# A change to a kernel

A Trainium2 kernel in Tile for eight cores. Each change is traced through the code before it is run; then its result is given, and at the end why.

## The inputs

From the reference program:

~~~python
kernel_name = 'mk_sandwich_d1_jaxref_r8_477394'
~~~

The reference program's inputs, by name, type and shape, before any split over the cores:

~~~text
L0_attn_x: bfloat16 [1, 2048, 256]
L0_attn_w_qkv: bfloat16 [256, 768]
L0_attn_w_o: bfloat16 [256, 256]
L0_ffn_ln_w: bfloat16 [256]
L0_ffn_ff_ln_w: bfloat16 [256]
L0_ffn_wq: bfloat16 [256, 2048]
L0_ffn_wk: bfloat16 [256, 512]
L0_ffn_wv: bfloat16 [256, 512]
L0_ffn_wo: bfloat16 [2048, 256]
L0_ffn_gate_w: bfloat16 [256, 8]
L0_ffn_w1: bfloat16 [8, 256, 896]
L0_ffn_w3: bfloat16 [8, 256, 896]
L0_ffn_w2: bfloat16 [8, 896, 256]
~~~

## The kernel

This version passes the check below. Lines that stand in the diff are not repeated here, as marked.

~~~python
import numpy as np
import concourse.bass as bass
import concourse.tile as tile
from concourse import mybir, masks
from concourse.kernels.custom_comms.mesh import tile_mesh_allgather_device
FP = mybir.dt.float32
BF = mybir.dt.bfloat16
HF = mybir.dt.float16
AF = mybir.ActivationFunctionType
# ... lines 10 to 16 stand in the diff
    pos = (8 * np.arange(256)[None, :] + np.arange(8)[:, None]).astype(np.float32)
    inv1 = (1.0 / 10000.0 ** (np.arange(0, 16, 2, dtype=np.float32) / 16)).astype(np.float32)
    f1 = inv1[(np.arange(128) % 16) % 8]
    a1 = (pos[:, None, :] * f1[None, :, None]).astype(np.float32)
    sgn1 = np.ones(128, np.float32)
    t1 = np.stack([np.cos(a1), np.sin(a1)], axis=2)
    inv2 = (1000000.0 ** (-np.arange(0, 128, 2, dtype=np.float32) / 128)).astype(np.float32)
    f2 = inv2[np.arange(128) % 64]
    a2 = (pos[:, None, :] * f2[None, :, None]).astype(np.float32)
    sg = np.where(np.arange(128) < 64, 1.0, -1.0).astype(np.float32)[None, :, None]
    t2 = np.stack([np.cos(a2), np.sin(a2) * sg], axis=2)
    r = np.arange(128) // 16
    ik = np.arange(128) % 16
    m = np.zeros((8, 128, 16), np.float32)
# ... lines 31 to 37 stand in the diff
def kernel(tc, ins, outs):
    nc = tc.nc
    out = outs[0]
    t1, t2, mk, hm = _tables()
    t1d = nc.inline_tensor(np.ascontiguousarray(t1.reshape(8, 128, 512)), name="rope1_tab")
# ... lines 43 to 48 stand in the diff
        work = st.enter_context(tc.tile_pool(name="work", bufs=2))
        wpool = st.enter_context(tc.tile_pool(name="wts", bufs=1))
        dram = st.enter_context(tc.tile_pool(name="dram", bufs=1, space=bass.MemoryType.DRAM))
        pacc = st.enter_context(tc.tile_pool(name="pacc", bufs=1, space=bass.MemoryType.PSUM))
        ps = st.enter_context(tc.tile_pool(name="ps", bufs=3, space=bass.MemoryType.PSUM))
        TAG = dict(K1r="A", QT="A", K1="B", wo2="B", wq2r="C", w2_6="C", qx="D", w13_7="D", V1="E", w2_7="E",
                   wq2="F", w13_6="F")
        def kt_(shape, dt, name):
            return const.tile(shape, dt, name=name, tag=TAG.get(name, name))
        def pst(shape, dt=FP, name="m"):
            return ps.tile(shape, dt, name=name, tag="S")
        k1src = dram.tile([128, 512], HF, name="k1src")
        k1all = dram.tile([8, 128, 512], HF, name="k1all")
        v1src = dram.tile([16, 16, 272], HF, name="v1src")
        v1all = dram.tile([8, 16, 16, 272], HF, name="v1all")
        gsrc = [dram.tile([2, 32768], HF, name=f"g2src{g}") for g in range(4)]
        gall = [dram.tile([2, 8, 32768], HF, name=f"g2all{g}") for g in range(4)]
        osrc = dram.tile([256, 256], BF, name="osrc")
        oall = dram.tile([8, 256, 256], BF, name="oall")
        cc = st.enter_context(tc.collective(replica_groups=GROUPS, sems=7,
                              shared_outs=[k1all[:], v1all[:]] + [g[:] for g in gall] + [oall[:]]))
        sems = list(cc.sems)
        def bcast(i, dst, src, pattern):
            return cc.remote_dma_broadcast_einops(dst, src, remote_sem=sems[i], repeat=pattern)
        def arrive(i, inc, dst):
            cc.wait_inc(sems[i], inc, acquire=[dst])
        pid = nc.sync.partition_id()
        xo = kt_([128, 2, 256], BF, "xo")
        xv = ins["L0_attn_x"][0, :, :].rearrange("(t p c) d -> p t (c d)", p=128, c=8)
        nc.sync.dma_start(out=xo[:], in_=xv[:, :, bass.ds(pid * 256, 256)])
        wqkv = kt_([128, 2, 768], BF, "wqkv")
        nc.scalar.dma_start(out=wqkv[:], in_=ins["L0_attn_w_qkv"][:, :].rearrange("(k p) n -> p k n", p=128))
        rt1 = kt_([128, 2, 256], FP, "rt1")
        nc.sync.dma_start(out=rt1[:], in_=t1d[bass.ds(pid, 1), :, :].rearrange("o p (a i) -> p (o a) i", a=2))
        hmt = kt_([128, 8], FP, "hmt")
# ... lines 84 to 89 stand in the diff
        masks.make_identity(nc, identf[:])
        ones = kt_([128, 1], BF, "ones")
        nc.vector.memset(ones[:], 1.0)
        shift = kt_([128, 1], FP, "shift")
        nc.vector.memset(shift[:], L2_SHIFT)
        mhalf = kt_([128, 2], FP, "mhalf")
        nc.gpsimd.memset(mhalf[:], -0.5)
        def bn(src, mv):
            s6 = work.tile([128, 6], FP, name="s6")
            nc.vector.bn_stats(out=s6[:], in_=src)
            nc.vector.bn_aggr(out=mv, in_=s6[:])
        def rsqrt(var_ap, nm):
            n = var_ap.shape[1]
            t = work.tile([128, n], FP, name="rv")
            nc.gpsimd.tensor_scalar(t[:], var_ap, 1e-5, None, OP.add)
            r = work.tile([128, n], FP, name=f"rs_{nm}")
            nc.gpsimd.tensor_tensor(r[:], t[:], mhalf[:, 0:n], OP.pow)
            return r
        wrot = kt_([128, 2, 512], BF, "wrot")
        w4 = wqkv[:, :, 0:512].rearrange("p k (h two j) -> p k h two j", two=2, j=8)
        r4 = wrot[:].rearrange("p k (h two j) -> p k h two j", two=2, j=8)
        for k in range(2):
            nc.vector.tensor_scalar(r4[:, k, :, 0, :], w4[:, k, :, 1, :], -1.0, None, OP.mult)
            nc.gpsimd.tensor_copy(r4[:, k, :, 1, :], w4[:, k, :, 0, :])
        xn = kt_([128, 2, 256], HF, "xn")
        mv = work.tile([128, 2, 2], FP, name="mva")
        for t in range(2):
            bn(xo[:, t, :], mv[:, t, :])
        r = rsqrt(mv[:, :, 1], "a")
        for t in range(2):
            nc.vector.tensor_scalar(xn[:, t, :], xo[:, t, :], mv[:, t, 0:1], r[:, t:t + 1], OP.subtract, OP.mult)
        def transpose4(src, nm, scale=None):
            p = pst([128, 2, 256], HF, "tp")
            for k in range(2):
                for t in range(2):
                    nc.tensor.transpose(p[:, k, t * 128:(t + 1) * 128], src[:, t, k * 128:(k + 1) * 128], ident[:])
            dst = kt_([128, 2, 256], HF, nm)
            if scale is None:
                nc.vector.tensor_copy(dst[:], p[:])
            else:
                for k in range(2):
                    nc.vector.tensor_scalar(dst[:, k, :], p[:, k, :], scale[:, k:k + 1], None, OP.mult)
            return dst
        xnT = transpose4(xn, "xnT")
        def proj1(col0, nm):
            pp = pst([128, 2, 2, 256], FP, "pp")
            for (i, w) in enumerate((wqkv, wrot)):
                for m in range(2):
                    for k in range(2):
                        nc.tensor.matmul(pp[:, i, m, :], lhsT=w[:, k, col0 + m * 128: col0 + (m + 1) * 128],
                                         rhs=xnT[:, k, :], start=(k == 0), stop=(k == 1))
            a = work.tile([128, 2, 256], HF, name="ra")
            b = work.tile([128, 2, 256], HF, name="rb")
            nc.vector.tensor_tensor(a[:], pp[:, 0, :, :], rt1[:, 0:1, :].to_broadcast([128, 2, 256]), OP.mult)
            nc.vector.tensor_tensor(b[:], pp[:, 1, :, :], rt1[:, 1:2, :].to_broadcast([128, 2, 256]), OP.mult)
            o = kt_([128, 2, 256], HF, nm)
            nc.vector.tensor_tensor(o[:], a[:], b[:], OP.add)
            return o
        kT = proj1(256, "kT1")
        nc.sync.dma_start(out=k1src[:], in_=kT[:].rearrange("p m i -> p (m i)"))
        ik = bcast(0, k1all[:].flatten(), k1src[:].flatten(), "R c -> S (R c)")
        vaug = kt_([128, 2, 16, 17], HF, "vaug")
        nc.vector.memset(vaug[:, :, :, 16:17], 1.0)
        pv = pst([128, 2, 256], FP, "pv")
        for t in range(2):
            for k in range(2):
                nc.tensor.matmul(pv[:, t, :], lhsT=xnT[:, k, t * 128:(t + 1) * 128], rhs=wqkv[:, k, 512:768],
                                 start=(k == 0), stop=(k == 1))
        nc.scalar.copy(vaug[:, :, :, 0:16], pv[:].rearrange("p t (h d) -> p t h d", d=16))
        for t in range(2):
            nc.scalar.dma_start(out=v1src[:, t * 8:(t + 1) * 8, :].rearrange("i k c -> k i c"),
                                in_=vaug[:, t, :, :].rearrange("p h c -> p (h c)"))
        iv = bcast(1, v1all[:].flatten(), v1src[:].flatten(), "R c -> S (R c)")
        qT = proj1(0, "qT1")
        qx = kt_([128, 2, 8, 256], HF, "qx")
        for m in range(2):
            for h in range(8):
                nc.vector.tensor_scalar(qx[:, m, h, :], qT[:, m, :], hmt[:, h:h + 1], None, OP.mult)
        arrive(0, ik, k1all[:])
        K1r = kt_([128, 8, 512], HF, "K1r")
        nc.sync.dma_start(out=K1r[:], in_=k1all[:].rearrange("r p c -> p r c"))
        K1 = kt_([128, 2, 16, 8, 16], HF, "K1")
        for m in range(2):
            nc.vector.tensor_copy(K1[:, m, :, :, :].rearrange("p k r i -> p r k i"),
                                  K1r[:, :, m * 256:(m + 1) * 256].rearrange("p r (k i) -> p r k i", i=16))
# ... lines 175 to 205 stand in the diff
        O1 = [pacc.tile([128, 16, 17], FP, name=f"o1_{b}", tag=f"acc{b}") for b in range(2)]
        chunks = [(kt, hc) for kt in range(16) for hc in range(4)]
        Ss, Ps = {}, {}
        def qk1(n):
            kt, hc = chunks[n]
            m, q0 = hc // 2, 16 * kt
            S = pst([128, 4, 256], FP, "S1")
            for j in range(2):
                h = (hc % 2) * 4 + 2 * j
                nc.tensor.matmul(S[:, 2 * j:2 * j + 2, q0:256],
                                 lhsT=K1[:, m, kt, :, :].rearrange("p r i -> p (r i)"),
                                 rhs=qx[:, m, h:h + 2, q0:256], start=True, stop=False, skip_group_check=True)
            for j in range(2):
                nc.tensor.matmul(S[:, 2 * j:2 * j + 2, q0:q0 + 16], lhsT=ident[:], rhs=mask[:],
                                 start=False, stop=True, skip_group_check=True)
            Ss[n] = S
        def ex1(n):
            kt, hc = chunks[n]
            q0, b0 = 16 * kt, (0 if kt < 8 else 1)
            P = work.tile([128, 4, 256], BF, name="P", tag="P", bufs=4)
            if q0 > b0 * 128:
                nc.gpsimd.memset(P[:, :, b0 * 128:q0], 0.0)
            nc.scalar.activation(P[:, :, q0:256], Ss.pop(n)[:, :, q0:256], AF.Exp, scale=0.25)
            Ps[n] = P
        def av1(n):
            kt, hc = chunks[n]
            b0 = 0 if kt < 8 else 1
            P = Ps.pop(n)
            for hh in range(4):
                h = hc * 4 + hh
                for b in range(b0, 2):
                    nc.tensor.matmul(O1[b][:, h, :], lhsT=P[:, hh, b * 128:(b + 1) * 128],
                                     rhs=V1[:, kt, h * 17:(h + 1) * 17],
                                     start=(kt == 0 and h == 0), stop=(kt == (7 if b == 0 else 15) and h == 15),
                                     skip_group_check=True)
        def pipeline(n, qk, ex, av, ahead=3, lag=1, after=None):
            for i in range(min(ahead, n)):
                qk(i)
            for i in range(n):
                ex(i)
                if i + ahead < n:
                    qk(i + ahead)
                if i >= lag:
                    av(i - lag)
                    if after:
                        after(i - lag)
            for i in range(max(0, n - lag), n):
                av(i)
# ... lines 254 to 259 stand in the diff
            for k in range(2):
                for c in range(n):
                    nc.gpsimd.tensor_copy(
                        dst[:, k, c * 512:(c + 1) * 512].rearrange("p (h two j) -> p h two j", two=2, j=64),
                        src[:, k, c * 512:(c + 1) * 512].rearrange("p (h j two) -> p h two j", two=2, j=64))
        lnf = kt_([128, 2], FP, "lnf")
        nc.vector.tensor_copy(lnf[:], lnw[:])
        fff = kt_([128, 2], FP, "fff")
        nc.vector.tensor_copy(fff[:], ffw[:])
        gwf = kt_([128, 2, 8], FP, "gwf")
        nc.vector.tensor_copy(gwf[:], gw[:])
        at = kt_([128, 2, 256], HF, "at")
        for b in range(2):
            rl = work.tile([128, 16], FP, name="rl1")
# ... lines 274 to 279 stand in the diff
        hb = kt_([128, 2, 256], HF, "hb")
        po = pst([128, 2, 256], FP, "po")
        mvb = work.tile([128, 2, 2], FP, name="mvb")
        for t in range(2):
            for k in range(2):
                nc.tensor.matmul(po[:, t, :], lhsT=atT[:, k, t * 128:(t + 1) * 128], rhs=wo1[:, k, :],
# ... lines 286 to 298 stand in the diff
        r3 = rsqrt(ms[:], "d")
        r23 = work.tile([128, 2], FP, name="r23")
        nc.gpsimd.tensor_tensor(r23[:], r2[:], r3[:], OP.mult)
        for t in range(2):
# ... lines 303 to 310 stand in the diff
                for k in range(2):
                    nc.tensor.matmul(p[:, j, :], lhsT=w[:, k, (h0_ + j) * 128:(h0_ + j + 1) * 128], rhs=hT[:, k, :],
                                     start=(k == 0), stop=(k == 1))
            a = work.tile([128, 2, 256], HF, name="ra")
            b = work.tile([128, 2, 256], HF, name="rb")
            nc.vector.tensor_tensor(a[:, 0:n, :], p[:, 0:n, :], rt2[:, 0:1, :].to_broadcast([128, n, 256]), OP.mult)
            for (lo, hi) in ((0, 64), (64, 0)):
                nc.vector.tensor_tensor(b[lo:lo + 64, 0:n, :], p[hi:hi + 64, 0:n, :],
                                        rt2[hi:hi + 64, 1:2, :].to_broadcast([64, n, 256]), OP.mult)
            nc.vector.tensor_tensor(dst, a[:, 0:n, :], b[:, 0:n, :], OP.add)
        v2 = kt_([128, 2, 512], HF, "v2")
        kT2 = kt_([128, 4, 256], HF, "kT2")
        QT = kt_([128, 16, 256], HF, "QT")
        gin = []
        for g in range(4):
            if g % 2 == 0:
                rope2(kT2[:, g:g + 2, :], wk2, g, 2)
            nc.sync.dma_start(out=gsrc[g][0, :].rearrange("(p i) -> p i", p=128), in_=kT2[:, g, :])
            if g == 0:
                for t in range(2):
                    pv2 = pst([128, 512], FP, "pv2")
                    for k in range(2):
                        nc.tensor.matmul(pv2[:], lhsT=hT[:, k, t * 128:(t + 1) * 128], rhs=wv2[:, k, :],
                                         start=(k == 0), stop=(k == 1))
                    nc.scalar.copy(v2[:, t, :], pv2[:])
            vd = gsrc[g][1, :].rearrange("(i k c) -> i k c", i=16, k=16)
            for t in range(2):
                nc.sync.dma_start(out=vd[:, t * 8:(t + 1) * 8, :].rearrange("i k c -> k i c"),
                                  in_=v2[:, t, g * 128:(g + 1) * 128])
            gin.append(bcast(2 + g, gall[g][:], gsrc[g][:], "R a c -> S a R c"))
# ... lines 341 to 353 stand in the diff
            nc.sync.dma_start(out=V2[:].rearrange("p k c -> p (k c)"),
                              in_=gall[g][1, :, :].rearrange("r (i x) -> (r i) x", i=16))
            K2 = work.tile([128, 16, 8, 16], HF, name="K2", tag="K2")
            nc.vector.tensor_copy(K2[:].rearrange("p k r i -> p r k i"),
                                  K2r[:].rearrange("p r (k i) -> p r k i", i=16))
            KV[g] = (K2, V2)
        def qk2(n):
            g, kt = divmod(n, 16)
            if kt == 0:
                load_kv(g)
            q0 = 16 * kt
            S = pst([128, 4, 256], FP, "S2")
            for j in range(2):
                nc.tensor.matmul(S[:, 2 * j:2 * j + 2, q0:256],
                                 lhsT=KV[g][0][:, kt, :, :].rearrange("p r i -> p (r i)"),
                                 rhs=QT[:, 4 * g + 2 * j:4 * g + 2 * j + 2, q0:256],
                                 start=True, stop=False, skip_group_check=True)
            for j in range(2):
# ... lines 372 to 379 stand in the diff
            q0 = 16 * kt
            P = work.tile([128, 4, 256], BF, name="P2", tag="P", bufs=4)
            nc.scalar.activation(P[:, :, q0:256], Ss.pop(n)[:, :, q0:256], AF.Exp, scale=scale2, bias=shift[:])
            Ps[n] = P
            if kt == 0:
                acc[g] = (work.tile([128, 4, 256], BF, name="aL", tag="aL"),
                          work.tile([128, 4, 256], BF, name="aP", tag="aP"))
            aL, aP = acc[g]
            if kt == 1:
                P0 = Ps[n - 1]
                nc.vector.tensor_tensor(aL[:, :, 16:256], P0[:, :, 16:256], P[:, :, 16:256], OP.add)
                nc.vector.tensor_copy(aL[:, :, 0:16], P0[:, :, 0:16])
            elif kt == POOL_KT[0]:
                nc.gpsimd.memset(aP[:, :, 0:q0], 0.0)
                nc.gpsimd.tensor_copy(aP[:, :, q0:256], P[:, :, q0:256])
            elif kt in POOL_KT:
                nc.gpsimd.tensor_tensor(aP[:, :, q0:256], aP[:, :, q0:256], P[:, :, q0:256], OP.add)
# ... lines 397 to 402 stand in the diff
            if kt == 0:
                O2[g] = [pacc.tile([128, 2, 256], FP, name=f"o2_{b}", tag=f"acc{b}") for b in range(2)]
            P = Ps.pop(n)
            for j in range(2):
                nc.tensor.matmul(O2[g][j][:, :, q0:256], lhsT=KV[g][1][:, kt, :], rhs=P[:, 2 * j:2 * j + 2, q0:256],
                                 start=(kt == 0), stop=(kt == 15), skip_group_check=True)
            if kt < 15:
                return
            aL, aP = acc[g]
            pl = pst([128, 2, 4], FP, "pl")
            for t in range(2):
                for h in range(4):
                    for (i, a) in enumerate((aL, aP)):
                        nc.tensor.matmul(pl[:, t, h:h + 1], lhsT=a[:, h, t * 128:(t + 1) * 128], rhs=ones[:],
# ... lines 417 to 425 stand in the diff
                    nc.tensor.matmul(pw[:, h, :], lhsT=OT[:, h, t * 128:(t + 1) * 128], rhs=wo2[:, 4 * g + h, :],
                                     start=True, stop=True)
                for h in range(4):
                    nc.vector.scalar_tensor_tensor(xp[:, t, :], pw[:, h, :], rl[:, t, h:h + 1], xp[:, t, :],
                                                   OP.mult, OP.add)
# ... lines 431 to 510 stand in the diff
            bn(xp[:, t, :], mvf[:, t, :])
        r = rsqrt(mvf[:, :, 1], "f")
        for t in range(2):
            yf = work.tile([128, 256], FP, name="yf")
            nc.vector.tensor_scalar(yf[:], xp[:, t, :], mvf[:, t, 0:1], r[:, t:t + 1], OP.subtract, OP.mult)
            nc.vector.tensor_tensor(ob[:, t, :], yf[:], x1[:, t, :], OP.add)
        nc.sync.dma_start(out=osrc[:].rearrange("(t p) d -> p t d", p=128), in_=ob[:])
        io = bcast(6, oall[:].flatten(), osrc[:].flatten(), "R c -> S (R c)")
        arrive(6, io, oall[:])
        nc.sync.dma_start(out=out[0, :, :].rearrange("(i c) d -> c i d", c=8), in_=oall[:])
~~~

## The check

Each version is built for the chip and then run in the instruction-level simulator with its race detector on. The run must end, and the outputs must be finite and agree with the reference within bounds. A version can fail by a data race, a semaphore race, a deadlock, NaN or inf, wrong values, a read of memory that it has not written, or a refusal by the build. The simulator fills memory that was never written with NaN and refuses most reads of bytes that still belong to an earlier tile. Tile gives a tile its slot at its first write; tiles of one tag take their slots in the order in which the code first writes them, while other ready work may be reordered; a deadlock over slots is found when the kernel is built. The race detector takes semaphore waits and drains, with what follows from them, as order. Queue order serves between TensorE's matmuls and transposes, except in the row-tile case below; on another engine it does not order a compute instruction's write after an earlier compute instruction's read, whatever the distance. It also counts as data races, when nothing orders them, two engines on one PSUM bank and 32-partition quadrant, reads included; two matmuls from different row tiles of one tiling mode into one bank and quadrant; and two Pool instructions in which different Q7 cores both read or both write the same 16 partitions, the cores being counted from each operand's start partition. A wait on an engine's compute instruction covers its earlier compute instructions. Most reads of SBUF or PSUM bytes last written under another tensor's name are refused, padding included.

## Change 1, to the kernel above

~~~diff
--- before.py
+++ after.py
@@ -10,7 +10,9 @@
 OP = mybir.AluOpType
 GROUPS = [list(range(8))]
 T, D = 2048, 256
-L2_SHIFT = -24.0
+L2_SHIFT = -20.0
+L_LO, L_HI = 1e-28, 1e35
+S1_MAX = 220.0
 def input_shard_spec():
     return {}
 def _tables():
@@ -31,7 +33,7 @@
     for c in range(8):
         iq = np.arange(16)[None, :]
         ok = (ik[:, None] < iq) | ((ik[:, None] == iq) & (r[:, None] <= c))
-        m[c] = np.where(ok, 0.0, -30000.0)
+        m[c] = np.where(ok, 0.0, -60000.0)
     hm = (np.arange(128)[:, None] // 16 == np.arange(8)[None, :]).astype(np.float32)
     m = np.stack([m, m], axis=2)
     return t1.astype(np.float32), t2.astype(np.float32), m, hm
@@ -43,6 +45,11 @@
     t2d = nc.inline_tensor(np.ascontiguousarray(t2.reshape(8, 128, 512)), name="rope2_tab")
     mkd = nc.inline_tensor(np.ascontiguousarray(mk.astype(np.float16)), name="mask_tab")
     hmd = nc.inline_tensor(np.ascontiguousarray(hm), name="hm_tab")
+    kg = (128 * np.arange(8)[:, None, None] + np.arange(8)[None, :, None] + 8 * np.arange(16)[None, None, :]).reshape(-1)
+    kgd = nc.inline_tensor(np.ascontiguousarray(np.broadcast_to(kg, (128, 1024)).astype(np.float16)), name="key_tab")
+    qg = (8 * (np.arange(128)[None, :, None, None] + 128 * np.arange(2)[None, None, :, None])
+          + np.arange(8)[:, None, None, None] - 1024 * np.arange(2)[None, None, None, :])
+    qgd = nc.inline_tensor(np.ascontiguousarray(qg.astype(np.float32).reshape(8, 128, 4)), name="query_tab")
     from contextlib import ExitStack
     with ExitStack() as st:
         const = st.enter_context(tc.tile_pool(name="const", bufs=1))
@@ -84,6 +91,8 @@
         nc.scalar.dma_start(out=hmt[:], in_=hmd[:, :])
         mask = kt_([128, 2, 16], HF, "mask")
         nc.sync.dma_start(out=mask[:], in_=mkd[bass.ds(pid, 1), :, :, :].rearrange("o p a i -> p (o a) i"))
+        qgt = kt_([128, 4], FP, "qgt")
+        nc.sync.dma_start(out=qgt[:], in_=qgd[bass.ds(pid, 1), :, :].rearrange("o p a -> p (o a)"))
         ident = kt_([128, 128], HF, "ident")
         masks.make_identity(nc, ident[:])
         identf = kt_([128, 128], FP, "identf")
@@ -175,31 +184,37 @@
         arrive(1, iv, v1all[:])
         V1 = kt_([128, 16, 272], HF, "V1")
         nc.sync.dma_start(out=V1[:], in_=v1all[:].rearrange("r i k c -> (r i) k c"))
+        def gated(dst, flat1):
+            nc.vector.tensor_copy(flat1, V1[:, 0, 0:1])
+        def load_gated(tile_, one, in_):
+            gated(tile_, one)
+            nc.sync.dma_start(out=tile_, in_=in_)
         wo1 = kt_([128, 2, 256], BF, "wo1")
-        nc.sync.dma_start(out=wo1[:], in_=ins["L0_attn_w_o"][:, :].rearrange("(k p) n -> p k n", p=128))
+        load_gated(wo1[:], wo1[:, 0, 0:1], ins["L0_attn_w_o"][:, :].rearrange("(k p) n -> p k n", p=128))
         rt2 = kt_([128, 2, 256], FP, "rt2")
-        nc.sync.dma_start(out=rt2[:], in_=t2d[bass.ds(pid, 1), :, :].rearrange("o p (a i) -> p (o a) i", a=2))
+        load_gated(rt2[:], rt2[:, 0, 0:1], t2d[bass.ds(pid, 1), :, :].rearrange("o p (a i) -> p (o a) i", a=2))
         lnw = kt_([128, 2], BF, "lnw")
         ffw = kt_([128, 2], BF, "ffw")
         with nc.allow_non_contiguous_dma(reason="tiny"):
-            nc.sync.dma_start(out=lnw[:], in_=ins["L0_ffn_ln_w"][:].rearrange("(k p) -> p k", p=128))
-            nc.sync.dma_start(out=ffw[:], in_=ins["L0_ffn_ff_ln_w"][:].rearrange("(k p) -> p k", p=128))
+            load_gated(lnw[:], lnw[:, 0:1], ins["L0_ffn_ln_w"][:].rearrange("(k p) -> p k", p=128))
+            load_gated(ffw[:], ffw[:, 0:1], ins["L0_ffn_ff_ln_w"][:].rearrange("(k p) -> p k", p=128))
         wk2r = kt_([128, 2, 512], BF, "wk2r")
-        nc.sync.dma_start(out=wk2r[:], in_=ins["L0_ffn_wk"][:, :].rearrange("(k p) n -> p k n", p=128))
+        load_gated(wk2r[:], wk2r[:, 0, 0:1], ins["L0_ffn_wk"][:, :].rearrange("(k p) n -> p k n", p=128))
         wv2 = kt_([128, 2, 512], BF, "wv2")
-        nc.sync.dma_start(out=wv2[:], in_=ins["L0_ffn_wv"][:, :].rearrange("(k p) n -> p k n", p=128))
+        load_gated(wv2[:], wv2[:, 0, 0:1], ins["L0_ffn_wv"][:, :].rearrange("(k p) n -> p k n", p=128))
         wq2r = kt_([128, 2, 2048], BF, "wq2r")
-        nc.sync.dma_start(out=wq2r[:], in_=ins["L0_ffn_wq"][:, :].rearrange("(k p) n -> p k n", p=128))
+        load_gated(wq2r[:], wq2r[:, 0, 0:1], ins["L0_ffn_wq"][:, :].rearrange("(k p) n -> p k n", p=128))
         gw = kt_([128, 2, 8], BF, "gw")
-        nc.sync.dma_start(out=gw[:], in_=ins["L0_ffn_gate_w"][:, :].rearrange("(k p) n -> p k n", p=128))
+        load_gated(gw[:], gw[:, 0, 0:1], ins["L0_ffn_gate_w"][:, :].rearrange("(k p) n -> p k n", p=128))
         w1s, w3s, w2s = [], [], []
         def load_expert(e):
             alloc = kt_ if e >= 6 else lambda sh, d, n: wpool.tile(sh, d, name=n)
             ab = alloc([128, 2, 2, 896], BF, f"w13_{e}")
             c = alloc([128, 7, 256], BF, f"w2_{e}")
-            nc.sync.dma_start(out=ab[:, 0, :, :], in_=ins["L0_ffn_w1"][e, :, :].rearrange("(k p) n -> p k n", p=128))
-            nc.sync.dma_start(out=ab[:, 1, :, :], in_=ins["L0_ffn_w3"][e, :, :].rearrange("(k p) n -> p k n", p=128))
-            nc.sync.dma_start(out=c[:], in_=ins["L0_ffn_w2"][e, :, :].rearrange("(k p) n -> p k n", p=128))
+            ld = load_gated if e < 6 else (lambda d, o, i: nc.sync.dma_start(out=d, in_=i))
+            ld(ab[:, 0, :, :], ab[:, 0, 0, 0:1], ins["L0_ffn_w1"][e, :, :].rearrange("(k p) n -> p k n", p=128))
+            ld(ab[:, 1, :, :], ab[:, 1, 0, 0:1], ins["L0_ffn_w3"][e, :, :].rearrange("(k p) n -> p k n", p=128))
+            ld(c[:], c[:, 0, 0:1], ins["L0_ffn_w2"][e, :, :].rearrange("(k p) n -> p k n", p=128))
             w1s.append(ab[:, 0, :, :]); w3s.append(ab[:, 1, :, :]); w2s.append(c)
         for e in range(6):
             load_expert(e)
@@ -254,6 +269,56 @@
                 if after:
                     after(i)
         pipeline(64, qk1, ex1, av1, ahead=2)
+        kgt = kt_([128, 1024], HF, "kgt")
+        identb = kt_([128, 128], BF, "identb")
+        nc.gpsimd.tensor_copy(identb[:], ident[:])
+        def safe_rows(lhsT, kflat, scale, t, av, l_out):
+            def scores(hf):
+                S = pst([128, 1024], FP, "Sx")
+                for j in range(2):
+                    nc.tensor.matmul(S[:, j * 512:(j + 1) * 512], lhsT=lhsT,
+                                     rhs=kflat[:, hf * 1024 + j * 512: hf * 1024 + (j + 1) * 512], start=True, stop=True)
+                sm = work.tile([128, 1024], FP, name="sm", tag="K2r", bufs=1)
+                nc.vector.tensor_scalar(sm[:], kgt[:], qgt[:, 2 * t + hf:2 * t + hf + 1], -1e30, OP.is_gt, OP.mult)
+                nc.vector.tensor_tensor(sm[:], sm[:], S[:], OP.add)
+                return sm
+            mx = work.tile([128, 2], FP, name="mx")
+            for hf in range(2):
+                nc.vector.reduce_max(out=mx[:, hf:hf + 1], in_=scores(hf)[:], axis=mybir.AxisListType.X)
+            nm = work.tile([128, 1], FP, name="nm")
+            nc.vector.tensor_tensor(nm[:], mx[:, 0:1], mx[:, 1:2], OP.max)
+            nc.vector.tensor_scalar(nm[:], nm[:], -scale, None, OP.mult)
+            l2 = work.tile([128, 2], FP, name="l2")
+            for hf in range(2):
+                P = work.tile([128, 1024], BF, name="Px", tag="P", bufs=4)
+                nc.scalar.activation(P[:], scores(hf)[:], AF.Exp, scale=scale, bias=nm[:], accum_out=l2[:, hf:hf + 1])
+                pt = pst([128, 8, 128], BF, "ptx")
+                for kt in range(8):
+                    nc.tensor.transpose(pt[:, kt, :], P[:, kt * 128:(kt + 1) * 128], identb[:])
+                PT = work.tile([128, 8, 128], BF, name="PTx", tag="P", bufs=4)
+                nc.vector.tensor_copy(PT[:], pt[:])
+                for kt in range(8):
+                    av(hf * 8 + kt, PT[:, kt, :])
+            nc.vector.tensor_tensor(l_out, l2[:, 0:1], l2[:, 1:2], OP.add)
+        absq = work.tile([128, 2, 256], HF, name="absq", tag="ra")
+        nc.vector.tensor_scalar(absq[:], qT[:], 0.0, None, OP.abs_max)
+        kmx = work.tile([128, 2], FP, name="kmx")
+        kh = work.tile([128, 2, 8], HF, name="kh")
+        pb = pst([8, 2, 256], FP, "pb")
+        for m in range(2):
+            nc.vector.tensor_reduce(out=kmx[:, m:m + 1], in_=K1[:, m, :, :, :].rearrange("p k r i -> p (k r i)"),
+                                    axis=mybir.AxisListType.X, op=OP.max, apply_absolute_value=True)
+            nc.vector.tensor_scalar(kh[:, m, :], hmt[:], kmx[:, m:m + 1], None, OP.mult)
+            nc.tensor.matmul(pb[:, m, :], lhsT=kh[:, m, :], rhs=absq[:, m, :], start=True, stop=True)
+        bmx = work.tile([8, 1], FP, name="bmx")
+        nc.vector.reduce_max(out=bmx[:], in_=pb[:], axis=mybir.AxisListType.XY)
+        pb1 = pst([1, 8], FP, "pb1")
+        nc.tensor.matmul(pb1[:], lhsT=bmx[:], rhs=identf[0:8, 0:8], start=True, stop=True)
+        bm1 = work.tile([1, 1], FP, name="bm1")
+        nc.vector.reduce_max(out=bm1[:], in_=pb1[:], axis=mybir.AxisListType.X)
+        ok1 = kt_([1, 1], mybir.dt.int32, "ok1")
+        nc.vector.tensor_scalar(ok1[:], bm1[:], S1_MAX, None, OP.is_le)
+        ok1v = nc.values_load(ok1[0:1, 0:1], min_val=0, max_val=1)
         wk2 = kt_([128, 2, 512], BF, "wk2")
         wq2 = kt_([128, 2, 2048], BF, "wq2")
         for (dst, src, n) in ((wk2, wk2r, 1), (wq2, wq2r, 4)):
@@ -274,6 +339,20 @@
             nc.vector.reciprocal(rl[:], O1[b][:, :, 16])
             nc.vector.tensor_tensor(at[:, b, :].rearrange("p (h d) -> p h d", d=16), O1[b][:, :, 0:16],
                                     rl[:].unsqueeze(2).to_broadcast([128, 16, 16]), OP.mult)
+        with tc.If(ok1v < 1):
+            nc.sync.dma_start(out=kgt[:], in_=kgd[:, :])
+            for t in range(2):
+                for h in range(16):
+                    m = h // 8
+                    ob_ = pacc.tile([128, 16], FP, name="osx", tag="acc0")
+                    def avx(kt, PT, ob_=ob_, h=h):
+                        nc.tensor.matmul(ob_[:], lhsT=PT, rhs=V1[:, kt, h * 17:h * 17 + 16],
+                                         start=(kt == 0), stop=(kt == 15))
+                    lx = work.tile([128, 1], FP, name="lx")
+                    safe_rows(qx[:, m, h % 8, t * 128:(t + 1) * 128], K1[:, m, :, :, :].rearrange("p k r i -> p (k r i)"),
+                              0.25, t, avx, lx[:])
+                    nc.vector.reciprocal(lx[:], lx[:])
+                    nc.vector.tensor_scalar(at[:, t, h * 16:(h + 1) * 16], ob_[:], lx[:], None, OP.mult)
         atT = transpose4(at, "atT")
         x1 = kt_([128, 2, 256], FP, "x1")
         h0 = kt_([128, 2, 256], FP, "h0")
@@ -286,13 +365,15 @@
                                  start=(k == 0), stop=(k == 1))
             bn(po[:, t, :], mvb[:, t, :])
         r = rsqrt(mvb[:, :, 1], "b")
-        mvc = work.tile([128, 2, 2], FP, name="mvc")
+        mvc = kt_([128, 2, 2], FP, "mvc")
         for t in range(2):
             y = work.tile([128, 256], FP, name="y1")
             nc.vector.tensor_scalar(y[:], po[:, t, :], mvb[:, t, 0:1], r[:, t:t + 1], OP.subtract, OP.mult)
             nc.vector.tensor_tensor(x1[:, t, :], y[:], xo[:, t, :], OP.add)
             bn(x1[:, t, :], mvc[:, t, :])
-        r2 = rsqrt(mvc[:, :, 1], "c")
+        r2w = rsqrt(mvc[:, :, 1], "c")
+        r2 = kt_([128, 2], FP, "r2k")
+        nc.gpsimd.tensor_copy(r2[:], r2w[:])
         ms = work.tile([128, 2], FP, name="ms")
         nc.gpsimd.tensor_tensor(ms[:], mvc[:, :, 1], r2[:], OP.mult)
         nc.gpsimd.tensor_tensor(ms[:], ms[:], r2[:], OP.mult)
@@ -303,8 +384,10 @@
             nc.vector.tensor_scalar(hb[:, t, :], x1[:, t, :], mvc[:, t, 0:1], r23[:, t:t + 1], OP.subtract, OP.mult)
         hT = transpose4(hb, "hT", scale=lnf)
         xp = kt_([128, 2, 256], FP, "xp")
-        for t in range(2):
-            nc.vector.tensor_scalar(xp[:, t, :], x1[:, t, :], mvc[:, t, 0:1], r2[:, t:t + 1], OP.subtract, OP.mult)
+        def init_xp():
+            for t in range(2):
+                nc.vector.tensor_scalar(xp[:, t, :], x1[:, t, :], mvc[:, t, 0:1], r2[:, t:t + 1], OP.subtract, OP.mult)
+        init_xp()
         def rope2(dst, w, h0_, n):
             p = pst([128, 2, 256], FP, "pq")
             for j in range(n):
@@ -341,13 +424,16 @@
             if g == 0:
                 for hp in range(2):
                     rope2(QT[:, 2 * hp:2 * hp + 2, :], wq2, 2 * hp, 2)
+        for hp in range(2, 5):
+            rope2(QT[:, 2 * hp:2 * hp + 2, :], wq2, 2 * hp, 2)
         wo2 = kt_([128, 16, 256], BF, "wo2")
         nc.sync.dma_start(out=wo2[:], in_=ins["L0_ffn_wo"][:, :].rearrange("(k p) n -> p k n", p=128))
         scale2 = 1.0 / float(np.sqrt(128.0))
         KV, acc = {}, {}
         POOL_KT = (2, 6, 10)
-        def load_kv(g):
-            arrive(2 + g, gin[g], gall[g][:])
+        def load_kv(g, wait=True):
+            if wait:
+                arrive(2 + g, gin[g], gall[g][:])
             K2r = work.tile([128, 8, 256], HF, name="K2r", tag="K2r", bufs=1)
             nc.sync.dma_start(out=K2r[:], in_=gall[g][0, :, :].rearrange("r (p i) -> p r i", p=128))
             V2 = work.tile([128, 16, 128], HF, name="V2", tag="V2")
@@ -372,8 +458,8 @@
                 nc.tensor.matmul(S[:, 2 * j:2 * j + 2, q0:q0 + 16], lhsT=ident[:], rhs=mask[:],
                                  start=False, stop=True, skip_group_check=True)
             Ss[n] = S
-            if kt in (4, 10) and g < 3:
-                hp = 2 * (g + 1) + (0 if kt == 4 else 1)
+            hp = {(1, 3): 5, (1, 9): 6, (2, 3): 7}.get((g, kt))
+            if hp:
                 rope2(QT[:, 2 * hp:2 * hp + 2, :], wq2, 2 * hp, 2)
         def ex2(n):
             g, kt = divmod(n, 16)
@@ -397,6 +483,7 @@
             elif kt > 1:
                 nc.vector.tensor_tensor(aL[:, :, q0:256], aL[:, :, q0:256], P[:, :, q0:256], OP.add)
         O2 = {}
+        okl = kt_([128, 4, 2, 4], FP, "okl")
         def av2(n):
             g, kt = divmod(n, 16)
             q0 = 16 * kt
@@ -417,9 +504,14 @@
                                          start=(i == 0), stop=(i == 1))
             rl = work.tile([128, 2, 4], FP, name="rl2")
             nc.vector.reciprocal(rl[:], pl[:])
+            ge = work.tile([128, 2, 4], FP, name="ge")
+            nc.vector.tensor_scalar(ge[:], pl[:], L_LO, None, OP.is_ge)
+            nc.vector.scalar_tensor_tensor(okl[:, g, :, :], pl[:], L_HI, ge[:], OP.is_le, OP.mult)
             OT = work.tile([128, 4, 256], BF, name="OT", tag="OT", bufs=1)
-            for j in range(2):
-                nc.vector.tensor_copy(OT[:, 2 * j:2 * j + 2, :], O2[g][j][:])
+            nc.vector.tensor_copy(OT[:, 0:2, :], O2[g][0][:])
+            nc.scalar.copy(OT[:, 2:4, :], O2[g][1][:])
+            wo_add(g, OT, rl)
+        def wo_add(g, OT, rl):
             for t in range(2):
                 pw = pst([128, 4, 256], FP, "pw")
                 for h in range(4):
@@ -431,80 +523,112 @@
         pipeline(64, qk2, ex2, av2, ahead=2)
         for e in (6, 7):
             load_expert(e)
-        hn = kt_([128, 2, 256], FP, "hn")
-        mve = work.tile([128, 2, 2], FP, name="mve")
-        for t in range(2):
-            bn(xp[:, t, :], mve[:, t, :])
-        ms2 = work.tile([128, 2], FP, name="ms2")
-        nc.gpsimd.tensor_tensor(ms2[:], mve[:, :, 0], mve[:, :, 0], OP.mult)
-        nc.gpsimd.tensor_tensor(ms2[:], ms2[:], mve[:, :, 1], OP.add)
-        r = rsqrt(ms2[:], "e")
-        for t in range(2):
-            nc.vector.tensor_scalar(hn[:, t, :], xp[:, t, :], r[:, t:t + 1], None, OP.mult)
-        htf = kt_([128, 2, 256], FP, "htf")
-        htb = kt_([128, 2, 256], BF, "htb")
-        p = pst([128, 2, 256], FP, "tpf")
-        for k in range(2):
-            for t in range(2):
-                nc.tensor.transpose(p[:, k, t * 128:(t + 1) * 128], hn[:, t, k * 128:(k + 1) * 128], identf[:])
-        for k in range(2):
-            nc.scalar.activation(htb[:, k, :], p[:, k, :], AF.Copy, scale=fff[:, k:k + 1])
-            nc.vector.tensor_scalar(htf[:, k, :], p[:, k, :], fff[:, k:k + 1], None, OP.mult)
-        we = kt_([128, 2, 8], FP, "we")
-        pg = pst([128, 2, 8], FP, "pg")
-        for t in range(2):
+        okm = work.tile([128, 1], FP, name="okm")
+        nc.vector.tensor_reduce(out=okm[:], in_=okl[:].rearrange("p g t h -> p (g t h)"), axis=mybir.AxisListType.X,
+                                op=OP.min)
+        okb = work.tile([128, 1], BF, name="okb")
+        nc.vector.tensor_copy(okb[:], okm[:])
+        pk = pst([1, 1], FP, "pk")
+        nc.tensor.matmul(pk[:], lhsT=okb[:], rhs=ones[:], start=True, stop=True)
+        ok2 = kt_([1, 1], mybir.dt.int32, "ok2")
+        nc.vector.tensor_scalar(ok2[:], pk[:], 127.5, None, OP.is_ge)
+        ok2v = nc.values_load(ok2[0:1, 0:1], min_val=0, max_val=1)
+        def ffn():
+            hn = kt_([128, 2, 256], FP, "hn")
+            mve = work.tile([128, 2, 2], FP, name="mve")
+            for t in range(2):
+                bn(xp[:, t, :], mve[:, t, :])
+            ms2 = work.tile([128, 2], FP, name="ms2")
+            nc.gpsimd.tensor_tensor(ms2[:], mve[:, :, 0], mve[:, :, 0], OP.mult)
+            nc.gpsimd.tensor_tensor(ms2[:], ms2[:], mve[:, :, 1], OP.add)
+            r = rsqrt(ms2[:], "e")
+            for t in range(2):
+                nc.vector.tensor_scalar(hn[:, t, :], xp[:, t, :], r[:, t:t + 1], None, OP.mult)
+            htf = kt_([128, 2, 256], FP, "htf")
+            htb = kt_([128, 2, 256], BF, "htb")
+            p = pst([128, 2, 256], FP, "tpf")
             for k in range(2):
-                nc.tensor.matmul(pg[:, t, :], lhsT=htf[:, k, t * 128:(t + 1) * 128], rhs=gwf[:, k, :],
-                                 start=(k == 0), stop=(k == 1))
-        for t in range(2):
-            lg = work.tile([128, 8], FP, name="lg")
-            nc.vector.tensor_copy(lg[:], pg[:, t, :])
-            top = work.tile([128, 8], FP, name="top")
-            nc.vector.max(out=top[:], in_=lg[:])
-            th = work.tile([128, 1], FP, name="th")
-            nc.vector.tensor_tensor(th[:], top[:, 0:1], top[:, 1:2], OP.subtract)
-            nc.scalar.activation(th[:], th[:], AF.Tanh, scale=0.5)
-            g2 = work.tile([128, 1], FP, name="g2")
-            nc.vector.tensor_scalar(g2[:], th[:], -0.5, 0.5, OP.mult, OP.add)
-            s1 = work.tile([128, 8], FP, name="s1")
-            nc.vector.tensor_scalar(s1[:], lg[:], top[:, 0:1], th[:], OP.is_ge, OP.mult)
-            s2 = work.tile([128, 8], FP, name="s2")
-            nc.vector.tensor_scalar(s2[:], lg[:], top[:, 1:2], g2[:], OP.is_ge, OP.mult)
-            nc.vector.tensor_tensor(we[:, t, :], s1[:], s2[:], OP.add)
-        fch = [(e, f0, min(2, 7 - f0)) for e in range(8) for f0 in (0, 2, 4, 6)]
-        Ys = {}
-        def gu(n):
-            e, f0, nf = fch[n]
-            p = pst([128, 2, 2, 256], FP, "gu")
-            for (i, w) in enumerate((w1s[e], w3s[e])):
+                for t in range(2):
+                    nc.tensor.transpose(p[:, k, t * 128:(t + 1) * 128], hn[:, t, k * 128:(k + 1) * 128], identf[:])
+            for k in range(2):
+                nc.scalar.activation(htb[:, k, :], p[:, k, :], AF.Copy, scale=fff[:, k:k + 1])
+                nc.vector.tensor_scalar(htf[:, k, :], p[:, k, :], fff[:, k:k + 1], None, OP.mult)
+            we = kt_([128, 2, 8], FP, "we")
+            pg = pst([128, 2, 8], FP, "pg")
+            for t in range(2):
+                for k in range(2):
+                    nc.tensor.matmul(pg[:, t, :], lhsT=htf[:, k, t * 128:(t + 1) * 128], rhs=gwf[:, k, :],
+                                     start=(k == 0), stop=(k == 1))
+            for t in range(2):
+                lg = work.tile([128, 8], FP, name="lg")
+                nc.vector.tensor_copy(lg[:], pg[:, t, :])
+                top = work.tile([128, 8], FP, name="top")
+                nc.vector.max(out=top[:], in_=lg[:])
+                th = work.tile([128, 1], FP, name="th")
+                nc.vector.tensor_tensor(th[:], top[:, 0:1], top[:, 1:2], OP.subtract)
+                nc.scalar.activation(th[:], th[:], AF.Tanh, scale=0.5)
+                g2 = work.tile([128, 1], FP, name="g2")
+                nc.vector.tensor_scalar(g2[:], th[:], -0.5, 0.5, OP.mult, OP.add)
+                s1 = work.tile([128, 8], FP, name="s1")
+                nc.vector.tensor_scalar(s1[:], lg[:], top[:, 0:1], th[:], OP.is_ge, OP.mult)
+                s2 = work.tile([128, 8], FP, name="s2")
+                nc.vector.tensor_scalar(s2[:], lg[:], top[:, 1:2], g2[:], OP.is_ge, OP.mult)
+                nc.vector.tensor_tensor(we[:, t, :], s1[:], s2[:], OP.add)
+            fch = [(e, f0, min(2, 7 - f0)) for e in range(8) for f0 in (0, 2, 4, 6)]
+            Ys = {}
+            def gu(n):
+                e, f0, nf = fch[n]
+                p = pst([128, 2, 2, 256], FP, "gu")
+                for (i, w) in enumerate((w1s[e], w3s[e])):
+                    for f in range(nf):
+                        for k in range(2):
+                            nc.tensor.matmul(p[:, i, f, :], lhsT=w[:, k, (f0 + f) * 128:(f0 + f + 1) * 128],
+                                             rhs=htb[:, k, :], start=(k == 0), stop=(k == 1))
+                Ss[n] = p
+            def act(n):
+                e, f0, nf = fch[n]
+                p = Ss.pop(n)
+                sg = work.tile([128, 2, 256], BF, name="sg", bufs=2)
+                nc.scalar.activation(sg[:, 0:nf, :], p[:, 0, 0:nf, :], AF.Silu)
+                ac = work.tile([128, 2, 256], BF, name="ac", bufs=2)
+                nc.vector.tensor_tensor(ac[:, 0:nf, :], p[:, 1, 0:nf, :], sg[:, 0:nf, :], OP.mult)
+                Ps[n] = ac
+            def down(n):
+                e, f0, nf = fch[n]
+                if f0 == 0:
+                    Ys[e] = pacc.tile([128, 2, 256], FP, name="ye", tag=f"acc{e % 2}")
+                y, ac = Ys[e], Ps.pop(n)
                 for f in range(nf):
-                    for k in range(2):
-                        nc.tensor.matmul(p[:, i, f, :], lhsT=w[:, k, (f0 + f) * 128:(f0 + f + 1) * 128],
-                                         rhs=htb[:, k, :], start=(k == 0), stop=(k == 1))
-            Ss[n] = p
-        def act(n):
-            e, f0, nf = fch[n]
-            p = Ss.pop(n)
-            sg = work.tile([128, 2, 256], BF, name="sg", bufs=2)
-            nc.scalar.activation(sg[:, 0:nf, :], p[:, 0, 0:nf, :], AF.Silu)
-            ac = work.tile([128, 2, 256], BF, name="ac", bufs=2)
-            nc.vector.tensor_tensor(ac[:, 0:nf, :], p[:, 1, 0:nf, :], sg[:, 0:nf, :], OP.mult)
-            Ps[n] = ac
-        def down(n):
-            e, f0, nf = fch[n]
-            if f0 == 0:
-                Ys[e] = pacc.tile([128, 2, 256], FP, name="ye", tag=f"acc{e % 2}")
-            y, ac = Ys[e], Ps.pop(n)
-            for f in range(nf):
+                    for t in range(2):
+                        nc.tensor.matmul(y[:, t, :], lhsT=ac[:, f, t * 128:(t + 1) * 128], rhs=w2s[e][:, f0 + f, :],
+                                         start=(f0 + f == 0 and t == 0), stop=(f0 + f == 6 and t == 1),
+                                         skip_group_check=True)
+                if f0 == 6:
+                    for t in range(2):
+                        nc.vector.scalar_tensor_tensor(xp[:, t, :], y[:, t, :], we[:, t, e:e + 1], xp[:, t, :],
+                                                       OP.mult, OP.add)
+            pipeline(32, gu, act, down, ahead=2)
+        ffn()
+        with tc.If(ok2v < 1):
+            nc.sync.dma_start(out=kgt[:], in_=kgd[:, :])
+            init_xp()
+            for g in range(4):
+                load_kv(g, wait=False)
+                K2, V2 = KV[g]
+                lx = work.tile([128, 2, 4], FP, name="lx2")
+                OT = work.tile([128, 4, 256], BF, name="OT", tag="OT", bufs=1)
                 for t in range(2):
-                    nc.tensor.matmul(y[:, t, :], lhsT=ac[:, f, t * 128:(t + 1) * 128], rhs=w2s[e][:, f0 + f, :],
-                                     start=(f0 + f == 0 and t == 0), stop=(f0 + f == 6 and t == 1),
-                                     skip_group_check=True)
-            if f0 == 6:
-                for t in range(2):
-                    nc.vector.scalar_tensor_tensor(xp[:, t, :], y[:, t, :], we[:, t, e:e + 1], xp[:, t, :],
-                                                   OP.mult, OP.add)
-        pipeline(32, gu, act, down, ahead=2)
+                    for j in range(4):
+                        ob_ = pacc.tile([128, 128], FP, name="osx", tag="acc0")
+                        def avx(kt, PT, ob_=ob_, V2=V2):
+                            nc.tensor.matmul(ob_[:], lhsT=V2[:, kt, :], rhs=PT, start=(kt == 0), stop=(kt == 15))
+                        safe_rows(QT[:, 4 * g + j, t * 128:(t + 1) * 128], K2[:].rearrange("p k r i -> p (k r i)"),
+                                  scale2, t, avx, lx[:, t, j:j + 1])
+                        nc.vector.tensor_copy(OT[:, j, t * 128:(t + 1) * 128], ob_[:])
+                rl = work.tile([128, 2, 4], FP, name="rl2")
+                nc.vector.reciprocal(rl[:], lx[:])
+                wo_add(g, OT, rl)
+            ffn()
         ob = kt_([128, 2, 256], BF, "ob")
         mvf = work.tile([128, 2, 2], FP, name="mvf")
         for t in range(2):
~~~

### Trace

1. Hunks in order.
- Constants: `L2_SHIFT` becomes -20; `L_LO`, `L_HI`, `S1_MAX` are new; the mask becomes -60000.
- Tables `kgd` (128×1024 fp16) and `qgd` (8×128×4 fp32); const tile `qgt`.
- `load_gated`: a Vector copy from V1 before each weight DMA, experts 0-5 included.
- After pipeline 1: `kgt`, `identb`, `safe_rows`, the bound chain ending in `ok1`, and `values_load`. It uses PSUM tag S and work tags K2r, P and ra.
- `tc.If(ok1v < 1)`: head-by-head attention into `at`, PSUM tag acc0.
- `mvc` and `r2` move to const; `init_xp` is named.
- rope2 for hp 2-4 moves early; 5-7 go to (1,3), (1,9), (2,3).
- `load_kv` gains `wait`; `okl`, `ge` and `wo_add` appear; OT's second half goes to ScalarE.
- `ok2`, `ffn()` as a function, and a second `If` that redoes attention 2 and the FFN.

2. Mask. -60000 is below fp16's largest finite magnitude, 65504. It passes through `ident` into S, and 0.25·(-60000) = -15000 gives exp 0. The shift of -20 multiplies numerator and denominator alike, so it cancels in `rl`. Closed.

3. Gated loads. `nc.vector.tensor_copy(flat1, V1[:, 0, 0:1])` reads 128 values that the V1 DMA wrote. The DMA then overwrites the column; Tile tracks that write after write. Could the Vector queue wait on something behind it? The V1 load needs `arrive(1, ...)`, whose send precedes it and depends on `vaug`, written earlier. No cycle. For e=6,7 the lambda is a plain DMA, needed for `w2_7` because it takes tag E, V1's own slot, while a gated copy would still read V1.

4. Bound chain. `kh` is [128,2,8] fp16 and `absq` fp16 [128,2,256], so `pb[:, m, :]` is [8,256], both m in one 2 KiB bank, each a single start/stop matmul. The second start clears bits but not data, and neither group accumulates afterwards. `bmx` [8,1] against `identf[0:8, 0:8]` gives [1,8], both fp32 with K=8. `reduce_max` gives [1,1], and `ok1` is int32 0 or 1. Each `reduce_max` reads one PSUM operand. `identf` was written by `make_identity`. Closed.

5. `safe_rows` indices. K1 flattens as kt·128 + r·16 + i; that key's position is 128kt + 8i + r. `kg` orders axes (kt, r, i) with the same formula. The query at partition p, tile t, is 8(p+128t)+core, less 1024·hf, stored at column 2t+hf. For t=0, hf=1, p=0, core=0 the value is -1024, so every key is masked. Half 0 supplies the maximum, and half 1 gives exp of about -2.5e29, which is 0. For t=1, hf=1, p=127, core=7 it is 1023, so all keys are admitted. Largest fp16 key is 1023, exact.

6. `safe_rows` slots. Sx is 4 KiB, two banks; S has three slots, 6 banks, and acc0/acc1 take 2: eight in all. `sm` is 4096 B under K2r (bufs 1), equal to K2r itself. Each `sm` is consumed before the next is written, so one slot suffices. Px and PTx are 2048 B under P. `ptx` is 2 KiB of BF, matching the input type and `identb`; its pairs are aligned words. `ob_` sits in acc0, a different bank from the S tiles, so the intervening starts do not clear its bits. Vector operations take S as their only PSUM input.

7. First `If`. Are `kgt`, K1, V1 and qx live? `kgt` is loaded at the top of the block; wo2 (tag B), w2_7 (E) and w13_7 (D) are written later, so their tags still hold K1, V1 and qx. O1 was read by the normalisation before the block, so acc0 is free. If the branch is skipped, `at` is already complete. Neither branch block contains a collective, so cores may diverge.

8. rope2 order. Group 1 needs heads 4-7 (hp 2,3), group 2 hp 4,5, group 3 hp 6,7. hp 2-4 come before the pipeline; 5 at n=19, 6 at n=25, 7 at n=35. Group 2 starts at n=32 and group 3 at n=48. All are written first. At n=19, S(18), S(19) and `pq` fill three slots; ex(17) precedes qk(19). wq2 is last read at n=35, before w13_6 takes tag F.

9. av2. `scalar_tensor_tensor` reads pl from PSUM and ge from SBUF: legal. ScalarE copies O2[g][1] from acc1 while Vector copies O2[g][0] from acc0: different banks, so no collision under the Trainium skill's PSUM rule. `okl` is written for g=0..3 before the minimum is taken. `pk` is 128 when all hold, against 127.5.

10. Second `If`. `load_kv(g, wait=False)` rereads gall, acquired earlier by arrive. QT (A) and wo2 (B) have no later tile on their tags. `init_xp` reads `mvc` and `r2`, now const. V2 as lhsT and PT as rhs give [d, q], the layout `wo_add` reads. `ffn()` a second time renews `hn`, `htf` and others whose earlier readers are finished; the expert tiles keep their slots.

11. Space in bytes, 32-byte padding. Const: tags A-F 49664; xo through mhalf 7136; wrot through qT1 7232; wo1 through wk2 9312; kgt, identb and small copies 2432; at through xp 10240, of which h0 is 2048; v2 through ob 10304; mvc, r2k, okl, ok1, ok2 256. Sum 96576. Expert pool 6·10752 = 64512. Work: small tiles 2304, ra/rb 4096, P 8192, K2r 4096, K2 8192, V2 8192, aL/aP 8192, y1/yf 4096, OT 2048, sg/ac 4096. Sum 53504. Total 214592.

12. The SBUF page gives about 208 KiB. The total is 1600 above. But h0 is created and no printed line writes it. A tile gets its slot at its first write, so h0 takes none: 212544, which leaves 448. Whether the pool reserves h0's tag regardless is not printed. This stays the main risk, and the reused tags K2r, ra and P keep the growth to about 3.3 KB.

13. `values_load` reads a written [1,1] int32 and the blocks use its value on whole-unit `If`s. Can the -20 shift flag good rows? L would have to leave 1e-28..1e35; the causal rows contain at least the token itself, so exp(-20) times a moderate score stays inside. Either branch computes the same result anyway.

14. Weighing. No ordering, shape or index fault was found. The only open fault is space: a refusal if h0 is counted, a fit by 448 bytes if it is not, and the slot-at-first-write rule favours the fit. The riskiest new access is the reread of K/V and QT in the second `If`, closed by the live tags and the earlier arrive. The forecast is a pass, with a build refusal for space as the alternative.

Verdict before the run: it passes the check (chance of passing: 57 in 100).

### Result

The version was refused by the build.

~~~text
ValueError: Not enough space for pool "wts" with 63 kb per partition, max_allocated=0 in MemoryType.SB. There was 61.28125 kb per partition left
Pool allocated at kernel.py:66
~~~

## Trying a fix

Step 12 names the fault. The message wants 63 kb (64512 bytes) for `wts` and finds 61.28125 kb (62752): 1760 short, against step 12's 1600 with `h0` counted. `yf` can take `y1`'s finished slots, a sure 2048 bytes; the unused `h0` goes too.

~~~diff
--- before.py
+++ after.py
@@ -356,5 +356,4 @@
         atT = transpose4(at, "atT")
         x1 = kt_([128, 2, 256], FP, "x1")
-        h0 = kt_([128, 2, 256], FP, "h0")
         hb = kt_([128, 2, 256], HF, "hb")
         po = pst([128, 2, 256], FP, "po")
@@ -636,5 +635,5 @@
         r = rsqrt(mvf[:, :, 1], "f")
         for t in range(2):
-            yf = work.tile([128, 256], FP, name="yf")
+            yf = work.tile([128, 256], FP, name="yf", tag="y1")
             nc.vector.tensor_scalar(yf[:], xp[:, t, :], mvf[:, t, 0:1], r[:, t:t + 1], OP.subtract, OP.mult)
             nc.vector.tensor_tensor(ob[:, t, :], yf[:], x1[:, t, :], OP.add)
~~~

`y1` and `yf` are both 1024 bytes in two slots, so sharing saves 2048 against 1760 missing; 288 bytes remain even if `h0` was never counted, 2336 if it was. The last `y1` is read long before the first `yf` is written, so no slot cycle arises. The new risk is small; the greater one is a fault in the two `If` blocks, their `values_load` or the second `ffn()`, none of which has yet been built or run. Chance of passing: 66 in 100.

The patched version stopped with an error in the simulator.

~~~text
concourse.bass_interp.WorkerFailure: Worker process crashed during simulation: 1 (exit code 1), 2 (exit code 1), 3 (exit code 1), 4 (exit code 1), 5 (exit code 1), 6 (exit code 1), 7 (exit code 1), 8 (exit code 1)
Worker 1 raised NotImplementedError: DVE TensorScalarPtr out=[dt.float16@absq_1218_set:[[512, 128], [1, 512]]] in=[dt.float16@qT1_225_set:[[512, 128], [1, 512]], 0] op0=AluOpType.abs_max reverse0=False op1=AluOpType.bypass reverse1=False apply_transpose=False is_tensor_scalar_addr=False is_scalar_tensor_tensor=False is_tensor_tensor_scan=False negate_second_output=False  update:S[DVE_88]+=17 layer=timed_kernel: abs_max has no VectorE implementation on trn2 (neuron-cc rejects it); use GpSimd
(The other workers' errors are in this exception's `raised`, and on stderr.)
~~~

### A second try, on top of the first

The space fault is gone: the version builds and reaches the simulator, where another fault that the refusal hid now shows. Worker 1 rejects the VectorE instruction that writes `absq` from `qT1`, because `abs_max` has no VectorE implementation on trn2. The line is `nc.vector.tensor_scalar(absq[:], qT[:], 0.0, None, OP.abs_max)`, which change 1 added and step 4 took for granted. It is the only printed use of `OP.abs_max`. The repair has to supply the same absolute value in fp16 by operations that the engine has. The larger of q times -1 and q is that value exactly, and `scalar_tensor_tensor` computes it in one instruction on the same engine, in place, so the bound chain keeps its order and its space. The message suggests GpSimd, but its handling of these dtypes is not shown.

~~~diff
--- before.py
+++ after.py
@@ -302,5 +302,5 @@
             nc.vector.tensor_tensor(l_out, l2[:, 0:1], l2[:, 1:2], OP.add)
         absq = work.tile([128, 2, 256], HF, name="absq", tag="ra")
-        nc.vector.tensor_scalar(absq[:], qT[:], 0.0, None, OP.abs_max)
+        nc.vector.scalar_tensor_tensor(absq[:], qT[:], -1.0, qT[:], OP.mult, OP.max)
         kmx = work.tile([128, 2], FP, name="kmx")
         kh = work.tile([128, 2, 8], HF, name="kh")
~~~

The new instruction uses `OP.mult` and `OP.max`, and the kernel already gives this call an immediate scalar elsewhere. Both inputs are `qT`, so they start in one quadrant, and the result is never negative. No tile is added. The remaining risk lies in what the simulator has not reached: the reduction with `apply_absolute_value=True`, `values_load`, the two `If` blocks and the second `ffn()`. These weigh more than the patched line. Chance of passing: 66 in 100.

The patched version passed the check.

The patched version passes, so both edits for space and the `absq` line cure the faults for the check; it was not run on a chip. No run tested the `yf` tag or the removal of `h0` alone. "In place" in the second try can only mean at the old line's position: the instruction reads `qT` and writes another tile, `absq`. The only added constraint is that `yf` waits for the slots of `y1`, long finished.

## Why change 1 failed

A pool is refused when its full size exceeds what earlier pools left; the first message shows this. Before the change about 1536 bytes were likely spare: the change adds 2592 in const tiles (2304 in `kgt` and `identb`, and 288 in `qgt`, `mvc`, `r2k`, `okl`, `ok1` and `ok2`) and a net 704 in small work tiles, so growth is 3296 in all.

Whether `h0` was charged is an inference. With its 2048 bytes counted, 160 bytes stay unexplained; without them, 2208 would. The passing run removed `h0` and shared `yf` together, so it does not decide this.

The second rule also comes from a message: VectorE on trn2 has no `abs_max`. The kernel before the change held no such operation, and the refusal for space hid the new one.

On a chip. The build refuses this version, so no program exists and nothing reaches a chip.

The trace in hindsight. Step 12 went wrong. Its own total was over the limit, close to the shortage in the message. It then struck out `h0` because "A tile gets its slot at its first write, so h0 takes none" and declared a fit with 448 bytes.

That rule says when a tile receives its slot. It does not say that a tag which was asked for costs no space in the pool. The step conceded that this was not settled, yet steps 12 and 14 leaned towards the fit, and a refusal deserved to be the forecast. The growth of "about 3.3 KB" was right, but tag reuse did not make it harmless: `kgt` had a fresh slot.

Step 4 followed shapes and dtypes of the bound chain and closed it without asking whether VectorE has each operation. Step 14 therefore called space "The only open fault", while `abs_max` would have stopped the version even with room to spare. The patched version mends both.

To carry over. When a change adds constant tiles to a kernel near the SBUF limit, sum every tag requested from each pool, its largest tile times its slots. Count a tag that is never written too, unless it is known to cost nothing, and expect a refusal when the total is over the limit. Check too that the engine named in each new instruction has the operation it is given.
